# A change to a kernel

A Trainium2 kernel in Tile. Each change is traced through the code before it is run; then its result is given, and at the end why.

## The inputs

From the reference program:

~~~python
kernel_name = 'mk_prb_d2_jaxref_r8_b16a71'
~~~

The reference program's inputs, by name, type and shape:

~~~text
L0_attn_x: float32 [16, 256, 256]
L0_attn_w_qkv: float32 [768, 256]
L0_attn_w_swiglu: float32 [2048, 256]
L0_attn_w_out: float32 [256, 1024]
L0_ffn_gate_w: float32 [256, 32]
L0_ffn_e_bias: float32 [32]
L0_ffn_Wu: float32 [32, 256, 128]
L0_ffn_Wd: float32 [32, 128, 256]
L0_ffn_Wsu: float32 [256, 512]
L0_ffn_Wsd: float32 [512, 256]
L1_attn_Wq_w: float32 [256, 256]
L1_attn_Wq_b: float32 [256]
L1_attn_Wo_w: float32 [256, 256]
L1_attn_Wo_b: float32 [256]
L1_attn_rms_w: float32 [256]
L1_ffn_gate_w: float32 [8, 256]
L1_ffn_gate_b: float32 [8]
L1_ffn_w1: bfloat16 [8, 176, 256]
L1_ffn_w2: bfloat16 [8, 256, 176]
L1_ffn_w3: bfloat16 [8, 176, 256]
L1_ffn_sw1: bfloat16 [176, 256]
L1_ffn_sw2: bfloat16 [256, 176]
L1_ffn_sw3: bfloat16 [176, 256]
~~~

## The kernel

This version passes the check below. Parts that the changes do not touch are left out, as marked.

~~~python
from contextlib import ExitStack
import concourse.bass as bass
import concourse.tile as tile
from concourse import mybir
from concourse._compat import with_exitstack
F32 = mybir.dt.float32
I32 = mybir.dt.int32
BF16 = mybir.dt.bfloat16
F32R = mybir.dt.float32r
U32 = mybir.dt.uint32
AF = mybir.ActivationFunctionType
ALU = mybir.AluOpType
AX = mybir.AxisListType
PSUM = bass.MemoryType.PSUM
P = 128
D = 256
KC = D // P
B, S = 16, 256
T = B * S
GT = 512
NG = T // GT
TT = GT // P
# ... lines 23 to 26 left out
SI = 512
NSI = SI // P
H, DK = 16, 16
HW = 32
HC = H * HW // P
E1, I1, TOPK1 = 8, 176, 2
HI = I1 // 2
W1 = 2 * KC * I1 + 2 * D
ET = 256
ES = ET // P
MT = -(-((T * TOPK0 + E0 * (P - 1)) // P) // ES)
MT1 = (T * TOPK1 + E1 * (ET - 1)) // ET
LN_EPS = 1e-5
RMS_EPS = 1.1920929e-07
NEG = -1e30
ROOT_BITS = 0x1FBD1DF5
C_ID, C_COS, C_SIN, C_QS, C_LT, C_IOTA = 0, 128, 160, 192, 193, 209
C_ROW, C_NHALF, C_EBASE, C_TOK = 241, 242, 243, 275
C_HALVES = C_TOK + T // P
C_END = C_HALVES + ES
C_TRI, C_ONE, C_MASK, C_ALL = C_END, C_END + P, C_END + 2 * P, C_END + 3 * P
# ... lines 48 to 59 left out
    both = np.concatenate([cos, cos], 1).reshape(2, P, DK)
# ... lines 61 to 73 left out
E = mybir.EngineType
class Weave:
    HOP = 0.15
    def __init__(self, room):
        self.free = {r: [(0.0, i) for i in range(n)] for r, n in room.items()}
        self.clock = {}
        self.events = {}
        self.ready = []
        self.parked = {}
        self.left = 0
    def add(self, gen, key, pace=0.0, begin=0.0):
        self.left += 1
        self.advance([key, pace, begin, None, gen, {}])
    def advance(self, s):
        s[3] = next(s[4], None)
        if s[3] is None:
            self.left -= 1
        else:
            self.park(s)
    def park(self, s):
        for e in s[3][2].get("need", ()):
            if e not in self.events:
                self.parked.setdefault(e, []).append(s)
                return
            s[2] = max(s[2], self.events[e])
        self.ready.append(s)
    def happen(self, e, t):
        self.events[e] = t
        for s in self.parked.pop(e, ()):
            self.park(s)
    def begins(self, s, first):
        eng, _, o = s[3]
        t = max(s[2], self.clock.get(eng, 0.0))
        get = list(o.get("get", ()))
        for i, r in enumerate(get):
            if "|" in r:
                ts = [(max(t, min(self.free[a])[0]), a) for a in r.split("|") if self.free[a]]
                ts = [x for x in ts if not self.behind(s, x[1], x[0], first)]
                if not ts:
                    return None
                get[i] = min(ts, key=lambda x: x[0])[1]
        for r in set(get):
            n = get.count(r)
            f = self.free[r]
            if len(f) < n:
                return None
            t = max(t, sorted(f)[n - 1][0])
        if any(self.behind(s, r, t, first) for r in get):
            return None
        return t, get
    def behind(self, s, r, t, first):
        return r in first and s[0] > first[r][0] and t >= first[r][1]
# ... lines 126 to 166 left out
def step(eng, cost, **o):
    return eng, cost, o
# ... lines 169 to 171 left out
    tc: tile.TileContext,
    x, w_qkv, w_sw, w_out, gate0, e_bias, wud, wsu, wsd,
    wq, gate1, bq, wo, wo_by_rows, bo, rms_w, gate_b, we1, ws1,
    consts, pads, out,
):
    nc = tc.nc
    def in_groups(ap):
        return ap.rearrange("(g t p) d -> g p t d", p=P, t=TT)
    def kc_rows(ap):
        return ap.rearrange("(k p) n -> p k n", p=P)
    const = ctx.enter_context(tc.tile_pool(name="const", bufs=1))
    wres = ctx.enter_context(tc.tile_pool(name="wres", bufs=1))
    work = ctx.enter_context(tc.tile_pool(name="work", bufs=2))
    ps = ctx.enter_context(tc.tile_pool(name="ps", bufs=1, space=PSUM))
    dram = ctx.enter_context(tc.tile_pool(name="dram", bufs=1, space=bass.MemoryType.DRAM))
    NW = 7
    BIG, MID, BANKS = 20, 14, 8
    w = Weave(
        dict(
            big=BIG, mid=MID, s=BANKS, o0=2, o1=1, up=1, pT=2, aT0=1, aT1=1,
            unit=2, weigh=2, xr=3, w=NW, mt=2, wc=4, rt=1, pp=2, rt1=1, chunk=4, mix1=2,
            at0=1, at1=1, xr1=3, w1r=3, w1b=3,
        )
    )
    def big(shape, name, dtype=F32):
        return work.tile(shape, dtype, tag="big", name=name, bufs=BIG)
    def mid(shape, name, dtype=F32):
        return work.tile(shape, dtype, tag="mid", name=name, bufs=MID)
    banks = [ps.tile([P, GT], F32, name=f"bank{i}") for i in range(BANKS)]
    def bank(shape, i=0):
        n = shape[1] if len(shape) == 2 else shape[1] * shape[2]
        ap = banks[w.ids["s"][i]][: shape[0], :n]
        return ap if len(shape) == 2 else ap.rearrange("p (a b) -> p a b", a=shape[1])
    def few(shape, name, dtype=F32, bufs=2):
        return work.tile(shape, dtype, tag=name, name=name, bufs=bufs)
    cst = const.tile([P, C_END], F32, name="cst")
    ident = cst[:, C_ID : C_ID + P]
    nhalf = cst[:, C_NHALF : C_NHALF + 1]
    g0_t = const.tile([P, KC, E0], F32, name="g0")
    eb_t = const.tile([P, E0], F32, name="eb")
    tri_r = const.tile([P, P], F32R, name="tri_r")
    ones_r = const.tile([P, P], F32R, name="ones_r")
    ones = ones_r.bitcast(F32)
    tri_b = const.tile([P, P], BF16, name="tri_b")
    ones_b = const.tile([P, P], BF16, name="ones_b")
    ident_b = const.tile([P, P], BF16, name="ident_b")
    mask_b = const.tile([P, 2 * P], BF16, name="mask_b")
    wq_t = const.tile([P, KC, D], F32, name="wq")
    g1_t = const.tile([P, KC, E1], F32, name="g1")
    wo_t = const.tile([P, KC, D], F32, name="wo")
    bq_t = const.tile([P, D], F32, name="bq")
    bo_t = const.tile([P, D], F32, name="bo")
    rw_t = const.tile([P, KC], F32, name="rw")
    gb_t = const.tile([P, E1], F32, name="gb")
    wqkvsu_t = wres.tile([P, KC, 3 * D + SI], F32, tag="wA", name="wqkvsu")
    wsw_t = wres.tile([P, KC, 2 * F0], F32, tag="wB", name="wsw")
    wdn_t = wres.tile([P, NF0 + NSI, D], F32, tag="wC", name="wdn")
    ws1_t = wres.tile([P, W1], F32R, tag="ws1", name="ws1")
    late = {}
    vones = [const.tile([P, 2, H, HW], F32, name=f"vones{i}") for i in range(2)]
    tops = [const.tile([P, H, 3], F32, name=f"tops{i}") for i in range(2)]
    peaks = const.tile([P, 2, P], F32, name="peaks")
    turned = [const.tile([P, 2, H, HW], F32, name=f"turned{i}") for i in range(2)]
    rows_d = dram.tile([T, D], F32, name="rows_d")
    res_d = dram.tile([T, D], F32, name="res_d")
    mid_d = dram.tile([T, D], F32, name="mid_d")
    rows1_d = dram.tile([T, D], F32, name="rows1_d")
    res1_d = dram.tile([T, D], F32, name="res1_d")
    mid1_d = dram.tile([T, D], F32, name="mid1_d")
    xg, og, rdg, resg, midg, rd1g, res1g, mid1g = (
        in_groups(a) for a in (x, out, rows_d, res_d, mid_d, rows1_d, res1_d, mid1_d)
    )
    xnT_d = dram.tile([NG, P, KC * GT], F32, name="xnT_d")
    we1r = we1.rearrange("(e p) n -> e p n", p=P)
    class Layer:
        def __init__(self, n, e, k, rows):
            self.n, self.e, self.k, self.rows = n, e, k, rows
            m = NG * TT * k
            self.nk = TT * k
            self.firsts = const.tile([P, m], F32, name=f"firsts{n}")
            self.at_u = const.tile([P, m], U32, name=f"at_u{n}")
            self.slots = const.tile([P, m], U32, name=f"slots{n}")
            self.pairs = const.tile([P, m, 2], I32, name=f"pairs{n}")
            self.count = const.tile([P, e], BF16, name=f"count{n}")
            self.perm = dram.tile([e * T, 2], I32, name=f"perm{n}")
            self.scattered = []
        def group(self, ap, g):
            return ap[:, g * self.nk : (g + 1) * self.nk]
    L0, L1 = Layer(0, E0, TOPK0, P), Layer(1, E1, TOPK1, ET)
    y0 = dram.tile([MT * ET, D], F32, name="y0")
    y0r = y0.rearrange("(m s p) d -> m p s d", p=P, s=ES)
    y1 = dram.tile([TOPK1 * T + MT1 * ET, D], F32, name="y1")
    y1g = y1[: TOPK1 * T, :].rearrange("(k g t p) d -> g k p t d", p=P, t=TT, k=TOPK1)
    wudr = wud.rearrange("(e p) n -> e p n", p=P)
    def load(name, lat, dst, src, eng=None):
        return name, lat, dst, src, eng
    def loads(items):
        for name, lat, dst, src, eng in items:
            yield step("POOL" if eng else "SP", 0.8 if eng else 0.5, lat=lat, aside=True, gives=[name])
            (eng or nc.sync).dma_start(dst, src)
    def matmul_k(ps_ap, lhs, rhs):
        for k in range(KC):
            nc.tensor.matmul(ps_ap, lhsT=lhs(k), rhs=rhs(k), start=(k == 0), stop=(k == KC - 1))
    def one_hot(fi, n, name):
        m = fi.shape[1]
        oh = mid([P, m, n], name)
        nc.vector.tensor_tensor(
            oh,
            cst[:, C_IOTA : C_IOTA + n].unsqueeze(1).to_broadcast([P, m, n]),
            fi.unsqueeze(2).to_broadcast([P, m, n]),
            ALU.is_equal,
        )
        return oh
    RUSH = 40.0
    xs, xns, xnTs, rss = {}, {}, {}, {}
    def norms(xt, key, need=lambda t: []):
# ... lines 288 to 297 left out
        rstd = few([P, TT], "rstd")
        nc.gpsimd.tensor_tensor(rstd, var, nhalf.to_broadcast([P, TT]), ALU.pow)
        yield step("DVE", 0.14)
        off = few([P, TT], "nmr")
# ... lines 302 to 314 left out
        nc.vector.tensor_scalar(ms, ms, RMS_EPS, None, ALU.add)
        yield step("POOL", 0.95, aside=True, rush=RUSH, gives=[("rs", key)])
        rss[key] = few([P, TT], "rs", bufs=NG)
        nc.gpsimd.tensor_tensor(rss[key], ms, nhalf.to_broadcast([P, TT]), ALU.pow)
    yTs, oTs = {}, {}
    def fetch(g):
        yield step("SP", 0.4, get=["big"], lat=(3.0, 9.0)[g] if g < 2 else 14.0, gives=[("x", g)])
        xs[g] = big([P, TT, D], "x")
        nc.sync.dma_start(xs[g], xg[g])
    def prep(g):
# ... lines 325 to 327 left out
        xn = xns[g]
        yield step("SP", 0.4, aside=True, lat=2.5, gives=[("rows", g)])
        nc.sync.dma_start(rdg[g], xn)
        for k in range(KC):
            yield step("PE", 0.6, get=["s"] + (["big"] if k == 0 else []))
            if k == 0:
                xnT = xnTs[g] = big([P, KC, GT], "xnT")
            tp = bank([P, TT, P])
            for t in range(TT):
                nc.tensor.transpose(tp[:, t, :], xn[:, t, k * P : (k + 1) * P], ident)
            flat = tp.rearrange("p t n -> p (t n)")
            if k % 2:
# ... lines 340 to 350 left out
    def route(g):
        yield step("PE", 3.0, get=["s", "rt"], need=[("xnT", g), "gate0"])
        xnT = xnTs[g]
        lg = bank([P, TT, E0])
        for t in range(TT):
            matmul_k(
# ... lines 357 to 359 left out
        sc = few([P, TT, E0], "sc", bufs=1)
        nc.scalar.activation(sc, lg, AF.Exp, scale=-1.0)
        yield step("DVE", 0.96)
        nc.vector.tensor_scalar(sc, sc, 1.0, None, ALU.add)
        nc.vector.reciprocal(sc, sc)
        yield step("DVE", 0.26)
        sfc = few([P, TT, E0], "sfc", bufs=1)
        nc.vector.tensor_tensor(sfc, sc, eb_t.unsqueeze(1).to_broadcast([P, TT, E0]), ALU.add)
        g8 = few([P, TT * NGR, 8], "g8", bufs=1)
        grp = sfc.rearrange("p t (g e) -> p (t g) e", g=NGR)
        for i in range(TT * NGR):
            if i % 4 == 0:
                yield step("DVE", 0.52)
            nc.vector.max(g8[:, i, :], grp[:, i, :])
        yield step("DVE", 0.7)
        gs = few([P, TT, NGR], "gs", bufs=1)
        nc.vector.tensor_tensor(
            gs.rearrange("p t g -> p (t g)"), g8[:, :, 0], g8[:, :, 1], ALU.add
        )
        four = [P, TT, NGR, NGR]
        rival = gs.unsqueeze(2).to_broadcast(four)
        own = gs.unsqueeze(3).to_broadcast(four)
        ge = few(four, "ge", bufs=1)
        gt = few(four, "gt", bufs=1)
        nc.vector.tensor_tensor(ge, rival, own, ALU.is_ge)
        nc.vector.tensor_tensor(gt, rival, own, ALU.is_gt)
        yield step("DVE", 0.7)
        lt = cst[:, C_LT : C_LT + 16].unsqueeze(1).to_broadcast([P, TT, 16])
        gef, gtf = (a.rearrange("p t i j -> p t (i j)") for a in (ge, gt))
        nc.vector.tensor_tensor(gef, gef, lt, ALU.mult)
        nc.vector.tensor_tensor(gtf, gtf, gef, ALU.max)
        rank = few([P, TT * NGR], "rank", bufs=1)
        nc.vector.tensor_reduce(rank, gt.rearrange("p t i j -> p (t i) j"), AX.X, ALU.add)
        yield step("DVE", 0.7)
        nc.vector.tensor_scalar(rank, rank, TOPG - 0.5, None, ALU.is_lt)
        nc.vector.tensor_tensor(
            grp, grp, rank.unsqueeze(2).to_broadcast([P, TT * NGR, 8]), ALU.mult
        )
        nc.vector.tensor_scalar(sfc, sfc, 0.0, None, ALU.add)
# ... lines 399 to 401 left out
        for t in range(TT):
            yield step("DVE", 0.3)
            nc.vector.max(m8[:, t, :], sfc[:, t, :])
            nc.vector.max_index(i8[:, t, :], m8[:, t, :], sfc[:, t, :])
        yield step("DVE", 0.78, get=["mid"])
# ... lines 407 to 410 left out
        nc.vector.tensor_reduce(
            sel, oh.rearrange("p (t k) n -> p t n k", k=TOPK0), AX.X, ALU.add
        )
        yield from placed(L0, g, oh, sel, sc)
        yield step("DVE", 0.7, put=["rt"], gives=[("at", 0, g)])
        wk3 = L0.group(L0.pairs.bitcast(F32)[:, :, 1], g).rearrange("p (t k) -> p t k", k=TOPK0)
        ws = few([P, TT], "ws")
        nc.vector.tensor_reduce(ws, wk3, AX.X, ALU.add)
        nc.vector.tensor_scalar(ws, ws, 1e-20, None, ALU.add)
        nc.vector.reciprocal(ws, ws)
        nc.vector.tensor_scalar(ws, ws, 2.5, None, ALU.mult)
        nc.vector.tensor_tensor(wk3, wk3, ws.unsqueeze(2).to_broadcast([P, TT, TOPK0]), ALU.mult)
    def placed(la, g, oh, sel, weights):
        k, e, n = la.k, la.e, la.nk
# ... lines 425 to 434 left out
        for t in range(TT):
            to = la.count if t == TT - 1 else past[:, t + 1, :]
            nc.vector.tensor_tensor(to, past[:, t, :], selb[:, t, :], ALU.add)
        yield step("PE", 0.35, get=["s"])
        rk = bank([P, TT, e])
        flat = lambda a: a.rearrange("p t n -> p (t n)")
        nc.tensor.matmul(flat(rk), lhsT=tri_b, rhs=flat(selb), start=True, stop=False)
        nc.tensor.matmul(flat(rk), lhsT=ones_b, rhs=flat(past), start=False, stop=True)
        yield step("DVE", 0.26, put=["s"])
        at = few([P, TT, e], f"at{la.n}", bufs=1)
        ebase = cst[:, C_EBASE : C_EBASE + e].unsqueeze(1).to_broadcast([P, TT, e])
        nc.vector.tensor_tensor(at, rk, ebase, ALU.add)
        four = [P, TT, k, e]
        yield step("DVE", 0.13 + 0.6 * slow, get=["mid"])
        oa = mid([P, n, e], "oa")
        oa4 = oa.rearrange("p (t k) n -> p t k n", k=k)
        nc.vector.tensor_tensor(oa4, oh4, at.unsqueeze(2).to_broadcast(four), ALU.mult)
        yield step("DVE", 0.35 + 0.6 * slow, put=["mid"])
        pl = few([P, n], f"pl{la.n}")
        nc.vector.tensor_reduce(pl, oa, AX.X, ALU.add)
        nc.vector.tensor_copy(la.group(la.at_u, g), pl)
        yield step("DVE", 0.13 + 0.6 * slow)
        nc.vector.tensor_tensor(oh4, oh4, weights.unsqueeze(2).to_broadcast(four), ALU.mult)
        yield step("DVE", 0.13 + 0.6 * slow, put=["mid"])
        nc.vector.tensor_reduce(
            la.group(la.pairs.bitcast(F32)[:, :, 1], g), oh, AX.X, ALU.add
        )
    apart = few([P, 1], "apart", bufs=1)
# ... lines 463 to 481 left out
    def place(la):
        e, ev = la.e, la.n
        nu, rb = ET // la.rows, T // la.rows
        eid = la.eid = few([1, nu * P], "eid" if ev else "to", I32, bufs=1)
        who = la.who = few([P, ES, P], "who", U32, bufs=1)
        share = la.share = few([P, ES, P], "share", bufs=1)
        base = few([P, e], f"base{ev}", bufs=1)
        yield step("PE", 0.3, get=["s"], need=[("count", ev, NG - 1)] + (["tiles0"] if ev else []))
        tot = bank([P, e])
        nc.tensor.matmul(tot, lhsT=ones_b, rhs=la.count, start=True, stop=True)
        yield step("DVE", 0.43, put=["s"])
        ni = few([P, e], f"ni{ev}", I32, bufs=1)
        nc.vector.tensor_scalar(ni, tot, float(la.rows - 1), None, ALU.add)
        nc.vector.tensor_scalar(ni, ni, la.rows.bit_length() - 1, None, ALU.arith_shift_right)
        tiles = few([P, e], f"tiles{ev}", bufs=1)
# ... lines 497 to 508 left out
        row = lambda j: cst[:, C_ROW + j : C_ROW + j + 1] if nu == 1 else cst[:, C_HALVES + j :][:, :1]
# ... lines 510 to 512 left out
        ecol = few([P, nu], f"ecol{ev}", bufs=1)
        nc.vector.tensor_reduce(ecol, past, AX.X, ALU.add)
        nc.vector.tensor_scalar(ecol, ecol, float(e - 1), None, ALU.min)
        yield step("PE", 0.4, get=["s"], aside=True)
        erow = bank([1, nu * P])
        for j in range(nu):
            nc.tensor.matmul(
                erow[:, j * P : (j + 1) * P], lhsT=ecol[:, j : j + 1], rhs=ident,
                start=True, stop=True,
            )
        blk = few([P, nu], f"blk{ev}", bufs=1)
        for j in range(nu):
            yield step("DVE", 0.78)
            own = few([P, e], f"own{ev}", bufs=1)
            col, b1 = ecol[:, j : j + 1], blk[:, j : j + 1]
            nc.vector.tensor_scalar(own, cst[:, C_IOTA : C_IOTA + e], col, None, ALU.is_equal)
            nc.vector.tensor_tensor(own, own, base, ALU.mult)
            nc.vector.tensor_reduce(b1, own, AX.X, ALU.add)
            nc.vector.tensor_tensor(b1, row(j), b1, ALU.subtract)
            nc.vector.scalar_tensor_tensor(b1, col, float(rb), b1, ALU.mult, ALU.add)
# ... lines 533 to 538 left out
        if ev:
            yield step("SP", 0.4, get=["mid"], aside=True, lat=3.0)
            pad = mid([P, ES, P], "pad")
            nc.sync.dma_start(pad.rearrange("p s m -> p (s m)"), pads)
        for j in range(nu):
# ... lines 544 to 555 left out
            for s in la.scattered:
                tc.add_manual_dep(
# ... lines 558 to 566 left out
        yield step("PE", 0.9, get=["s"], put=["mid"])
        wt = bank([P, 2 * ES, P])
        for i in range(2 * ES):
            nc.tensor.transpose(
                wt[:, i, :], who_f[:, i // ES, i % ES * P : (i % ES + 1) * P], ident
            )
        if ev:
            yield step("DVE", 0.78)
            to = la.to = few([P, ES, P], "to", U32, bufs=1)
            nc.vector.scalar_tensor_tensor(pad, wt[:, :ES, :], 0.0, pad, ALU.is_equal, ALU.mult)
            nc.vector.scalar_tensor_tensor(to, wt[:, :ES, :], -1.0, pad, ALU.add, ALU.add)
            yield step("DVE", 0.39, put=["mid"], gives=[("who", ev)])
            nc.vector.tensor_scalar(who, to, T - 1, None, ALU.bitwise_and)
        else:
            yield step("DVE", 0.39, gives=[("who", ev)])
# ... lines 582 to 593 left out
        for g in range(NG):
# ... lines 595 to 598 left out
            yield step("DVE", 0.13 + 0.6 * slow)
            nc.vector.tensor_tensor(oh, oh, base.unsqueeze(1).to_broadcast([P, n, e]), ALU.mult)
            yield step("DVE", 0.43 + 0.6 * slow, put=["mid"], gives=[("slots", ev, g)])
            off = few([P, n], f"off{ev}")
# ... lines 603 to 608 left out
    w_ring = work.tile([P, 3, 2 * I0 + D], F32, tag="pT", name="w_ring", bufs=2)
    xr_ring = work.tile([P, 3, ES * D], F32, tag="pT", name="xr_ring", bufs=2)
# ... lines 611 to 615 left out
    def fetch_w():
        for m in range(MT):
            for i in range(ES):
                yield step("SP", 1.3, get=["w"], need=[("eid", 0)], lat=0.0)
                w_at[m, i] = w.ids["w"][0]
                c = i * P + m
                v = nc.sync.value_load(L0.eid[0:1, c : c + 1], min_val=0, max_val=E0 - 1)
                nc.sync.dma_start(wslots[w_at[m, i]], wudr[v])
                yield step("DMA", 0.85, lat=2.0, gives=[("w", m, i)], aside=True)
# ... lines 625 to 692 left out
    def lane(j, n):
        for m in range(j, MT, n):
            yield from expert_tile(m)
# ... lines 696 to 798 left out
    def opened(o, turn, n, need=()):
        yield step("PE", 0.0, get=[turn] + ["s"] * n, need=need, gives=[("o", o)])
        oTs[o] = [bank([P, 2, D], j) for j in range(n)]
        o_ids[o] = [("s", i) for i in w.ids["s"]]
    U0, US = NF0 // 2, NSI // 2
    def two_chunks(w_of, rhs):
        ap = bank([P, 2, S], w_of[1])
        for i in range(2):
            for k in range(KC):
                nc.tensor.matmul(
                    ap[:, i, :], lhsT=w_of[0](i, k), rhs=rhs[:, k, :],
                    start=(i == 0 and k == 0), stop=(i == 1 and k == KC - 1),
                )
        return ap
    def down0(g, b, c, h):
        into((g, b), [U0 + US], [(h[:, i, :], wdn_t[:, c + i, :]) for i in range(2)])
    def gated(g, b, f):
        need = [("yT", g, b), ("o", (g, b)), "wsw"]
        yield step("PE", 1.72, get=["unit", "s", "s"], need=need)
        yT = yTs[g, b]
        at = lambda first: lambda i, k: wsw_t[:, k, first + (2 * f + i) * P :][:, :P]
# ... lines 820 to 833 left out
    def shared(g, b, f):
        yield step("PE", 1.72, get=["unit", "s"], need=[("xnT", g), ("o", (g, b)), "wsu"])
        at = lambda i, k: wqkvsu_t[:, k, 3 * D + (2 * f + i) * P :][:, :P]
        u = two_chunks((at, 0), xnTs[g][:, :, b * S : (b + 1) * S])
        yield step("ACT", 0.53, get=["mid"], put=["s", "unit"])
        h = mid([P, 2, S], "hs")
        nc.scalar.activation(h, u, AF.Relu)
        yield step("ACT", 0.53)
        nc.scalar.activation(h, h, AF.Square)
        yield step("PE", 1.72, put=["mid"], need=["wsd"], gives=[("dn", g, b, U0 + f)])
        down0(g, b, NF0 + 2 * f, h)
    def onto(o, turn, r, need, after):
        yield step("DVE", 0.0, need=need)
        n = len(oTs[o])
        for j in range(n):
            yield step("DVE", 0.61, put=[o_ids[o][j]] + ([turn] + after if j == n - 1 else []))
            rows = r[:, 2 * j : 2 * j + 2, :]
            nc.vector.tensor_tensor(rows, rows, oTs[o][j], ALU.add)
# ... lines 852 to 856 left out
        need = [("dn", g, b, c) for c in range(U0 + US)]
# ... lines 858 to 866 left out
    def late_ring():
        need = [("u", g, b, f) for g in range(NG) for b in range(GT // S) for f in range(U0)]
        need += [("dn", g, b, f) for g in range(NG) for b in range(GT // S) for f in range(U0 + US)]
        yield step("PE", 0.0, need=need, gives=["ring1"])
        late["b"] = wres.tile([P, 3, W1], BF16, tag="wC", name="w1_b")
        late["w"] = wres.tile([P, 3, W1], F32R, tag="wB", name="w1_ring")
    def scaled():
        for k in range(KC):
            yield step("DVE", 0.26, need=["wq", "rms_w"], gives=["wqs"] if k else [])
            nc.vector.tensor_scalar(
                wq_t[:, k, :], wq_t[:, k, :], rw_t[:, k : k + 1], None, ALU.mult
            )
    def heads():
        for i in range(2):
            yield step("ACT", 0.53, need=["tiles0"])
            nc.scalar.copy(
                vones[i][:, :, :, DK:].rearrange("p j h w -> p (j h) w"),
                ones[:, : HW - DK].unsqueeze(1).to_broadcast([P, 2 * H, HW - DK]),
            )
        for i in range(2):
# ... lines 887 to 893 left out
    def chosen(g):
        for k in range(TOPK0):
            for t in range(TT):
                yield step(
                    "POOL", 1.17, get=["big"] if t == 0 else [], lat=3.5, aside=True,
                    need=["tiles0", ("slots", 0, g), ("mix1", g)], gives=[("y", g, k)] if t == TT - 1 else [],
                )
# ... lines 901 to 909 left out
    def combine(g):
        need = [("x1", g, b) for b in range(GT // S)] + ["tiles0"]
# ... lines 912 to 918 left out
        xn = xns[NG + g]
        yield step("SP", 0.4, aside=True, lat=2.5, gives=[("rows1", g)])
        nc.sync.dma_start(rd1g[g], xn)
        for k in range(KC):
            yield step("PE", 0.6, get=["s"] + (["big"] if k == 0 else []))
            if k == 0:
                xnT = big([P, KC, GT], "xnT1")
            tp = bank([P, TT, P])
            for t in range(TT):
                nc.tensor.transpose(tp[:, t, :], xn[:, t, k * P : (k + 1) * P], ident)
            yield step("ACT", 0.53, put=["s"])
            nc.scalar.copy(xnT[:, k, :], tp.rearrange("p t n -> p (t n)"))
        yield step("SP", 0.4, aside=True, lat=2.5, gives=[("xnT1", g)])
        nc.sync.dma_start(xnT_d[g], xnT.rearrange("p k n -> p (k n)"))
        yield step("DVE", 1.06, aside=True)
        nc.vector.tensor_tensor(xt, xt, xn, ALU.add)
        yield step("DVE", 1.06, aside=True, need=["bo"])
        nc.vector.tensor_tensor(xt, xt, bo_t.unsqueeze(1).to_broadcast([P, TT, D]), ALU.add)
        yield step("PE", 2.0, get=["s"], need=["gate1"])
        lg = bank([P, TT, E1])
        for t in range(TT):
            matmul_k(
# ... lines 941 to 947 left out
    def route1(g):
# ... lines 949 to 953 left out
        yield step("ACT", 0.26)
        nc.scalar.activation(e, e, AF.Exp, scale=-1.0)
        yield step("DVE", 0.43)
        nc.vector.tensor_scalar(u, e, 1.0, None, ALU.add)
# ... lines 958 to 968 left out
        sp = few(n, "sp", bufs=1)
        nc.vector.scalar_tensor_tensor(sp, lg, 0.0, l, ALU.max, ALU.add)
        root = few(n, "root", bufs=1)
        bits = root.bitcast(I32)
# ... lines 973 to 982 left out
        key = few(n, "key", bufs=1)
        nc.vector.tensor_tensor(key, sp, gb_t.unsqueeze(1).to_broadcast(n), ALU.add)
        m8 = few([P, TT, 8], "r0m8", bufs=1)
        i8 = few([P, TT, 8], "r0i8", U32, bufs=1)
        for t in range(TT):
            yield step("DVE", 0.3)
            nc.vector.max(m8[:, t, :], key[:, t, :])
            nc.vector.max_index(i8[:, t, :], m8[:, t, :], key[:, t, :])
        yield step("DVE", 0.35)
# ... lines 992 to 995 left out
        nc.vector.tensor_tensor(
            oh,
            cst[:, C_IOTA : C_IOTA + E1].unsqueeze(1).to_broadcast([P, TT * k, E1]),
            fi.unsqueeze(2).to_broadcast([P, TT * k, E1]),
            ALU.is_equal,
        )
        yield step("DVE", 0.17)
        sel = few(n, "r1sel", bufs=1)
        nc.vector.tensor_reduce(
            sel, oh.rearrange("p (t k) n -> p t n k", k=k), AX.X, ALU.add
        )
        yield from placed(L1, g, oh, sel, sp)
        yield step("DVE", 0.0, put=["rt1"], gives=[("at", 1, g)])
    def fetch_w1(m):
        yield step("SP", 1.5, get=["w1b"], need=[("eid", 1), "ring1"], lat=3.0)
        v = nc.sync.value_load(L1.eid[0:1, m : m + 1], min_val=0, max_val=E1 - 1)
        nc.sync.dma_start(late["b"][:, m % 3, :], we1r[v])
        yield step("ACT", 1.07, get=["w1r"], put=["w1b"], gives=[("w1", m)])
        nc.scalar.copy(late["w"][:, m % 3, :], late["b"][:, m % 3, :])
# ... lines 1015 to 1030 left out
    def up1(wt, which, c):
        return lambda k: wt[:, (2 * k + which) * I1 + c * HI :][:, :HI]
    def down1(wt, c):
        return wt[:HI, 2 * KC * I1 + c * D :][:, :D]
    y1_written, y1_ins = [], []
    def expert_tile1(m):
        yield step("PE", 0.6, get=["s"], need=[("xr1", m)], put=["xr1", "mid"])
        tp = bank([P, KC, ET])
        for k in range(KC):
            for i in range(ES):
                nc.tensor.transpose(
                    tp[:, k, i * P : (i + 1) * P], xr1[m][:, i, k * P : (k + 1) * P], ident
                )
        yield step("ACT", 0.53, get=["mid"])
# ... lines 1045 to 1050 left out
        for which in range(2):
# ... lines 1052 to 1056 left out
            wt = late["w"][:, m % 3, :]
            h = bank([HI, 2, ET])
            for c in range(2):
                w_c = up1(wt, which, c)
                n = 2 * KC
                for i in range(n):
                    nc.tensor.matmul(
                        h[:, c, :],
                        lhsT=w_c(i // 2),
# ... lines 1066 to 1084 left out
        yield step("PE", 0.95, get=["s"], put=["mid", "mid", "w1r"])
        o = bank([P, ES, D])
        for i in range(ES):
            for c in range(2):
                for j, h in enumerate((hi, lo)):
                    nc.tensor.matmul(
                        o[:, i, :],
                        lhsT=h[:, c, i * P : (i + 1) * P],
# ... lines 1093 to 1102 left out
        for i in range(ES):
# ... lines 1104 to 1109 left out
            ins = nc.gpsimd.indirect_dma_start(
                out=y1,
                out_offset=bass.IndirectOffsetOnAxis(ap=L1.to[:, i, m : m + 1], axis=0),
                in_=y[:, i, :],
                in_offset=None,
# ... lines 1115 to 1119 left out
    def lane1(j, n):
        for m in range(j, MT1, n):
            yield from expert_tile1(m)
    LAST = NG - 1, GT // S - 1
    def rows_of(r):
        return slice(HW * r, HW * (r + 1))
    qks = {}
    def room(g):
        yield step(
            "SP", 0.4, get=[f"aT{g % 2}", "big", "big", "big"], need=[("xnT1", g)], lat=3.5,
            gives=[("room", g)],
        )
        aTs[g] = [big([P, 2, GT], "aT") for _ in range(2)]
        xnT = xnTs[NG + g] = big([P, KC, GT], "xnT2")
        nc.sync.dma_start(xnT.rearrange("p k n -> p (k n)"), xnT_d[g])
    def half(g):
        yield step("SP", 0.4, get=["big"] * 3, need=[("xnT1", g), ("po", g, 1, 0)], lat=3.5)
        xnT = big([P, KC, GT], "xnT3")
        hi, lo = halves[g] = [big([P, KC, GT], n, F32R) for n in ("xnhi", "xnlo")]
        nc.sync.dma_start(xnT.rearrange("p k n -> p (k n)"), xnT_d[g])
        for k in range(KC):
            yield step("ACT", 0.53)
            nc.scalar.copy(hi[:, k, :], xnT[:, k, :])
            yield step("DVE", 0.65, put=["big"] * k, gives=[("n1", g)] if k else [])
            nc.vector.tensor_tensor(
                lo[:, k, :], xnT[:, k, :], hi[:, k, :].bitcast(F32), ALU.subtract
            )
    def project(g, b):
# ... lines 1148 to 1153 left out
        for j in range(2):
            t = 2 * b + j
            yield step("PE", 0.95, get=["s"])
            pq = bank([P, D])
            matmul_k(pq, lambda k: xnT[:, k, t * P : (t + 1) * P], lambda k: wq_t[:, k, :])
            last = ("pq", g, 1 - b) in w.events and j == 1
# ... lines 1160 to 1164 left out
                vo[:, j, :, :DK],
                pq.rearrange("p (h d) -> p h d", d=DK),
                rs[:, t : t + 1],
                bq_t.rearrange("p (h d) -> p h d", d=DK),
                ALU.mult,
                ALU.add,
            )
        hd = DK // 2
        whole, half = [P, 2, H, DK], [P, 2, H, hd]
        cos, sin = (
            cst[:, c : c + 2 * DK].rearrange("p (j d) -> p j d", d=DK).unsqueeze(2)
            for c in (C_COS, C_SIN)
        )
        r3 = tu[:, :, :, HC : HC + DK]
        yield step("DVE", 0.74)
        nc.vector.tensor_tensor(r3, vo[:, :, :, :DK], cos.to_broadcast(whole), ALU.mult)
        yield step("DVE", 0.52, get=["mid"])
        tmp = mid(whole, "tmp")
        nc.vector.tensor_tensor(
            tmp[:, :, :, :hd], vo[:, :, :, hd:DK], sin[:, :, :, :hd].to_broadcast(half), ALU.mult
        )
        yield step("DVE", 0.39)
        nc.vector.tensor_tensor(
            tmp[:, :, :, hd:], vo[:, :, :, :hd], sin[:, :, :, hd:].to_broadcast(half), ALU.mult
        )
        yield step("DVE", 0.65, put=["mid"])
        nc.vector.tensor_tensor(r3, r3, tmp, ALU.add)
        for two in range(HC // 2):
            yield step("PE", 0.6, get=["s"] + (["big", "big"] if two == 0 else []))
            if two == 0:
                kT, qT = qks[g, b] = [big([P, HC, S], n) for n in ("kT", "qT")]
            tp = flip(tu, two)
            cs = slice(2 * two, 2 * two + 2)
            yield step("ACT", 0.53, aside=True, gives=[("kT", g, b, two)])
            nc.scalar.copy(kT[:, cs, :], tp)
            yield step("ACT", 0.62, put=["s"], gives=[("qT", g, b, two)])
            nc.scalar.activation(qT[:, cs, :], tp, AF.Identity, scale=cst[:, C_QS : C_QS + 1])
    def flip(src, two):
        flat = src.rearrange("p j h w -> p j (h w)")
        tp = bank([P, 2, S])
        for i in range(2):
            c = (2 * two + i) * P
            for j in range(2):
                nc.tensor.transpose(tp[:, i, j * P : (j + 1) * P], flat[:, j, c : c + P], ident)
        return tp
    def masked(four, lhsT, rhs):
        for s in four:
            ends = s.rearrange("p (i n) -> p i n", n=P)[:, 0::2, :]
            nc.tensor.matmul(ends, lhsT=lhsT, rhs=rhs, start=False, stop=True)
    def maxima(g, b, c):
        need = [("kT", g, b, c // 2), ("qT", g, b, c // 2)]
        yield step("PE", 1.4, get=["s"] * 4, need=need)
        kT, qT = qks[g, b]
        four = [bank([P, 3 * P], r) for r in range(4)]
        for i in range(2):
            n = (i + 1) * P
            for r in range(4):
                nc.tensor.matmul(
                    four[r][:, i * P : i * P + n],
                    lhsT=qT[rows_of(r), c, i * P : (i + 1) * P],
                    rhs=kT[rows_of(r), c, :n],
                    start=(i == 0),
                    stop=False,
                )
        masked(four, ident_b, mask_b)
        for r in range(4):
            yield step("DVE", 0.48, put=["s"], gives=[("max", g, b, c)] if r == 3 else [])
            nc.vector.tensor_reduce(
                tops[b][:, c * 4 + r, :],
                four[r].rearrange("p (i n) -> p i n", n=P),
                AX.X,
                ALU.max,
            )
    def shifts(g, b):
        for two in range(HC // 2):
            yield step("DVE", 0.43, need=[("max", g, b, 2 * two + i) for i in range(2)])
            hs = slice(8 * two, 8 * two + 8)
            to = lambda j: peaks[:, j, :].rearrange("p (r w) -> p w r", w=HW)[
                :, 2 * two : 2 * two + 2, :
            ]
            of = lambda i: tops[b][:, hs, i].rearrange("p (c r) -> p c r", r=4)
            nc.vector.tensor_copy(to(0), of(0))
            nc.vector.tensor_tensor(to(1), of(1), of(2), ALU.max)
            yield step("PE", 0.35, get=["s"])
            tp = bank([P, S])
            for j in range(2):
                nc.tensor.transpose(tp[:, j * P : (j + 1) * P], peaks[:, j, :], ident)
            yield step("DVE", 0.61, put=["s"], gives=[("mT", g, b, two)])
            qT = qks[g, b][1][:, 2 * two : 2 * two + 2, :]
            nc.vector.tensor_tensor(
                qT, qT, tp.unsqueeze(1).to_broadcast([P, 2, S]), ALU.add
            )
    def weigh(g, b, c):
        yield step("PE", 1.0, get=["weigh"] + ["s"] * 4, need=[("mT", g, b, c // 2)])
        kT, mT = qks[g, b]
        four = [bank([P, 3 * P], r) for r in range(4)]
        for i in range(2):
            q, n = (0, 2 * P) if i == 0 else (2 * P, P)
            for r in range(4):
                nc.tensor.matmul(
                    four[r][:, q : q + n],
                    lhsT=kT[rows_of(r), c, i * P : (i + 1) * P],
                    rhs=mT[rows_of(r), c, i * P :],
                    start=(i == 0),
                    stop=(i == 1),
                )
        for r in range(4):
            yield step("ACT", 0.44, get=[] if r else ["pT"], put=["s"])
            if r == 0:
                pT = work.tile([P, 3, 4, P], F32, tag="pT", name="pT", bufs=2)
            nc.scalar.activation(
                pT[:, :, r, :], four[r].rearrange("p (b n) -> p b n", n=P), AF.Exp
            )
        yield step("POOL", 1.0, rush=RUSH)
        ends_of = pT.rearrange("p n r q -> p n (r q)")[:, 0::2, :].rearrange("p n (r q) -> p n r q", r=4)
        nc.gpsimd.affine_select(
            out=ends_of, in_=ends_of, pattern=[[0, 2], [0, 4], [1, P]],
            compare_op=ALU.is_ge, fill=0.0, base=0, channel_multiplier=-1,
        )
        ends = (g, b) == LAST
        yield step("PE", 1.7 if ends else 0.8, get=["s"] * (1 + ends), put=["pT", "weigh"])
        at_o = w.ids["s"]
        outs = [(bank([P, S], n), n) for n in range(1 + ends)]
        for o, n in outs:
            for i in range(2):
                for r in range(4):
                    nc.tensor.matmul(
                        o[rows_of(r), i * P :],
                        lhsT=ones[:, :HW] if n else vones[b][:, i, c * 4 + r, :],
                        rhs=pT[:, 2 * i : i + 2, r, :],
                        start=(i == 0),
                        stop=(i == 1),
                    )
        o, to = outs[0][0], aTs[g][c % 2][:, c // 2, b * S : (b + 1) * S]
        if ends:
            yield step("DVE", 1.65, get=["mid"], put=[("s", at_o[1])])
            over = mid([P, S], "over")
            nc.vector.reciprocal(over, outs[1][0])
            yield step("DVE", 0.36, put=["mid", ("s", at_o[0])], gives=[("po", g, b, c)])
            nc.vector.tensor_tensor(to, o, over, ALU.mult)
            return
        yield step("ACT", 0.35, put=["s"], gives=[("po", g, b, c)])
        nc.scalar.copy(to, o)
    def shares(g, b):
        yield step(
            "SP", 1.1, need=[("po", g, b, c) for c in range(HC)], lat=2.0,
            put=["big", "big", f"at{b}"], gives=[("packed", g, b)] if (g, b) == LAST else [],
        )
        if (g, b) == LAST:
            return
        aT, cols = aTs[g], slice(b * S, (b + 1) * S)
        sums = dram.tile([H, S], F32, tag="sums", name="sums", bufs=2)
        heads_of = sums.rearrange("(k c r) q -> c r k q", c=2, r=4)
        for c in range(2):
            nc.sync.dma_start(heads_of[c], aT[c][DK::HW, :, cols])
        for c in range(2):
            if c == 0:
                yield step(
                    "SP", 2.4, get=[] if b else ["big"], need=[("aP", g)] if b else [], aside=True,
                    gives=[] if b else [("aP", g)],
                )
# ... lines 1326 to 1328 left out
            else:
                yield step("SP", 2.4, aside=True, lat=2.3, gives=[("packed", g, b)])
            for r in range(4):
                j = (4 * c + r) * DK
                nc.sync.dma_start(aP[j : j + DK, :, :], aT[c][HW * r : HW * r + DK, :, cols])
            if c == 0:
# ... lines 1335 to 1341 left out
                over_d = dram.tile([H, S], F32, tag="over", name="over", bufs=2)
# ... lines 1343 to 1352 left out
    def unpacked(g):
        need = [("packed", g, b) for b in range(GT // S)]
        yield step("PE", 0.0, need=need, put=[f"aT{g % 2}", "big", "big"])
    NC1 = 2
    def n_of(g):
        return [NC1 + KC, NC1 + (HC if g == LAST[0] else KC)]
    def attended(g):
        ends = g == LAST[0]
        for i in range(KC):
            yield step(
                "PE", 0.9 if ends else 1.75,
                need=[("o", NG + g), ("aT", g, 0), "wo"] + [("aT", g, 1)] * (not ends),
                put=["big"] if i == KC - 1 else [], gives=[("dn1", g, NC1 + i)],
            )
            into(NG + g, n_of(g), [(aPs[g][:, i, :], wo_t[:, i, :])], [0] if ends else None)
        if ends:
            for c in range(HC):
                yield step(
# ... lines 1371 to 1374 left out
    def wo_rows():
        yield step("SP", 0.4, get=["big"], need=[("po", LAST[0], 0, HC - 1)], lat=4.0, gives=["wo_rows"])
        late["wo"] = big([P, HC, D], "wo_rows")
        nc.sync.dma_start(late["wo"], wo_by_rows.rearrange("(c p) n -> p c n", p=P))
    def chunk(g, c):
        hs = []
        yield step("PE", 0.95, get=["chunk", "up", "s"], need=[("n1", g), "ws1", ("po", g, 1, 1 if g == LAST[0] else HC - 1)])
        for which in range(2):
            if which:
                yield step("PE", 0.95, aside=True, get=["s"], put=["up"], gives=[("h3", g, c)])
            h = bank([HI, GT])
            w_c = up1(ws1_t, which, c)
            n = 2 * KC
            for i in range(n):
                nc.tensor.matmul(
                    h,
                    lhsT=w_c(i // 2),
# ... lines 1392 to 1414 left out
    LATE = NG - 1
    def added(g, r):
        for k in range(TOPK1):
# ... lines 1418 to 1420 left out
            for other in y1_ins:
                tc.add_manual_dep(
# ... lines 1423 to 1430 left out
    def closed1(g):
        need = [("res1", g)] + [("aT", g, 0)] * (g < LATE)
        yield step("SP", 0.4, get=["big"], need=need, lat=2.5)
        r = big([P, TT, D], "r1")
        nc.sync.dma_start(r, res1g[g])
        if g >= LATE:
            yield from added(g, r)
        need = [("dn1", g, c) for c in range(NC1 + KC + (HC if g == LAST[0] else 0))]
        yield from onto(NG + g, "o1", r, need, ["big", "big"])
        yield step("SP", 0.4, lat=2.5, put=["big"], gives=[("x2", g)])
        nc.sync.dma_start(og[g] if g >= LATE else mid1g[g], r)
    def finish(g):
        yield step("SP", 0.4, get=["big"], need=[("x2", g), "tiles1"], lat=2.5)
        r = big([P, TT, D], "r2")
        nc.sync.dma_start(r, mid1g[g])
        yield from added(g, r)
        yield step("SP", 0.4, lat=2.5, need=[("fin", g)], put=["big"])
        nc.sync.dma_start(og[g], r)
    w.add(fetch(0), -100)
    w.add(
        loads([
            load("cst", 3.5, cst, consts[:, :C_END]),
        ]), -99,
    )
    few3 = mid([P, 3, P], "tris")
    w.add(
        loads([
            load("gate0", 4.0, g0_t, kc_rows(gate0)),
            load("tris", 4.5, few3.rearrange("p i n -> p (i n)"), consts[:, C_END:]),
            load("wqkv", 6.0, wqkvsu_t[:, :, : 3 * D], kc_rows(w_qkv)),
            load("e_bias", 7.0, eb_t, e_bias.partition_broadcast(P)),
        ]), -98,
    )
    w.add(fetch(1), -97)
    w.add(
        loads([
            load("wsw", 16.0, wsw_t, kc_rows(w_sw)),
            load("w_out", 20.0, wdn_t[:, :NF0, :], kc_rows(w_out)),
            load("wsu", 22.0, wqkvsu_t[:, :, 3 * D :], kc_rows(wsu)),
            load("wsd", 24.0, wdn_t[:, NF0:, :], kc_rows(wsd)),
        ]), -96,
    )
    def start():
        yield step("DVE", 0.0, get=["mid"])
        tri, one, mask = (few3[:, i, :] for i in range(3))
        yield step("DVE", 0.3, need=["tris", "cst"])
        nc.vector.tensor_copy(tri_r, tri)
        nc.vector.tensor_copy(ones_r, one)
        yield step("DVE", 0.3)
        nc.vector.tensor_copy(tri_b, tri)
        nc.vector.tensor_copy(ones_b, one)
        yield step("DVE", 0.7, put=["mid"])
        nc.vector.tensor_copy(ident_b, ident)
        for i in range(2):
            nc.vector.tensor_copy(mask_b[:, i * P : (i + 1) * P], mask)
        yield step("DVE", 0.17)
        for la in (L0, L1):
            nc.vector.tensor_copy(
                la.pairs[:, :, 0].rearrange("p (t k) -> p t k", k=la.k),
                cst[:, C_TOK : C_TOK + NG * TT].unsqueeze(2).to_broadcast([P, NG * TT, la.k]),
            )
            if la is L1:
                for k in range(TOPK1):
                    col = la.pairs[:, :, 0].rearrange("p (t k) -> p t k", k=la.k)[:, :, k]
                    nc.vector.tensor_scalar(col, col, k * T + 1, None, ALU.add)
            nc.vector.memset(la.count, 0.0)
        yield step("POOL", 0.45, get=["mid"])
        zero = mid([P, 2 * 64], "zero", I32)
        nc.gpsimd.memset(zero, 0)
        yield step("SP", 0.4, put=["mid"], lat=6.0)
        for la in (L0, L1):
            n = la.e * T // P // 64
            nc.sync.dma_start(
                la.perm.rearrange("(p n f) o -> p n (f o)", p=P, n=n),
                zero.unsqueeze(1).to_broadcast([P, n, 2 * 64]),
            )
    w.add(start(), -50)
    for g in range(2, NG):
        w.add(fetch(g), 5 * g - 20)
    DENSE = [0, 10, 20] + [34 + 4 * i for i in range(NG - 3)]
    for g in range(NG):
        w.add(prep(g), 5 * g - 40 if g < 2 else 5 * g - 16, 0.1)
        w.add(route(g), 5 * g - 14, 0.1)
        w.add(spread(L0, g), 5 * g - 10, 0.3)
        for b in range(GT // S):
            at = DENSE[g] + 5 * b
            early = at - 10 if g else -40 + b
            for t in (2 * b, 2 * b + 1):
                w.add(mix_tile(g, t), early, 0.2)
            w.add(mix(g, b), early, 0.1)
            w.add(opened((g, b), "o0", 1, [("yT", g, b)]), at)
            for f in range(U0):
                w.add(gated(g, b, f), at + f * 0.8)
            for f in range(US):
                w.add(shared(g, b, f), at + (U0 + f) * 0.8)
            w.add(closed(g, b), at + 5)
    w.add(place(L0), 23)
    first, each = 24.0, 10 / MT
    w.add(fetch_w(), first - 3, each / 2)
    for m in range(MT):
# ... lines 1531 to 1548 left out
    for g in range(NG):
        early = max(DENSE[g] + 9, 34) + 0.5 * g
        w.add(chosen(g), early)
        w.add(combine(g), early, 0.1)
        w.add(route1(g), early + 2, 0.1)
        w.add(spread(L1, g), early + 4)
        at = 38 + 10 * g
        w.add(room(g), at - 6)
        for b in range(GT // S):
            ab = at + 4.5 * b
            w.add(project(g, b), ab)
            for c in range(HC):
                w.add(maxima(g, b, c), ab + 1 + c * 0.8)
                w.add(weigh(g, b, c), ab + 5 + c * 0.8)
            w.add(shifts(g, b), ab + 4.5)
            w.add(shares(g, b), ab + 8)
# ... lines 1565 to 1584 left out
def kernel(**inputs):
# ... lines 1586 to 1590 left out
    def expert1(w1, w3, w2):
        up = np.concatenate([w1.T, w3.T], 1).reshape(KC, P, 2 * I1).transpose(1, 0, 2)
        down = np.zeros((P, 2, D), w2.dtype)
        down[:HI] = w2.T.reshape(2, HI, D).transpose(1, 0, 2)
        return np.concatenate([up.reshape(P, -1), down.reshape(P, -1)], 1)
    def rows_apart(wo):
        apart = np.zeros((H, HW, D), wo.dtype)
        apart[:, :DK] = wo.reshape(H, DK, D)
        return apart.reshape(H * HW, D)
# ... lines 1600 to 1632 left out
    }
    nc = bacc.Bacc("TRN2", target_bir_lowering=False, num_devices=1)
    sent, args = {}, []
    for name, v in arrays.items():
        v = np.ascontiguousarray(v)
        sent[f"in_{name}"] = v
        args.append(
            nc.dram_tensor(f"in_{name}", v.shape, mybir.dt.from_np(v.dtype), kind="ExternalInput").ap()
        )
    args.append(nc.dram_tensor("out", (T, D), F32, kind="ExternalOutput").ap())
# ... lines 1643 to 1647 left out
~~~

## The check

Each version is built for the chip and then run in the instruction-level simulator with its race detector on. The run must end, and the outputs must be finite and agree with the reference within bounds. A version can fail by a data race, a semaphore race, a deadlock, NaN or inf, wrong values, a read of memory that it has not written, or a refusal by the build. The simulator fills memory that was never written with NaN and refuses most reads of bytes that still belong to an earlier tile. Tile gives a tile its slot at its first write; tiles of one tag take their slots in the order in which the code first writes them, while other ready work may be reordered; a deadlock over slots is found when the kernel is built.

## Change 1, to the kernel above

~~~diff
--- before.py
+++ after.py
@@ -215,7 +215,7 @@
     tri_b = const.tile([P, P], BF16, name="tri_b")
     ones_b = const.tile([P, P], BF16, name="ones_b")
     ident_b = const.tile([P, P], BF16, name="ident_b")
-    mask_b = const.tile([P, 2 * P], BF16, name="mask_b")
+    mask_b = const.tile([P, 4 * P], BF16, name="mask_b")
     wq_t = const.tile([P, KC, D], F32, name="wq")
     g1_t = const.tile([P, KC, E1], F32, name="g1")
     wo_t = const.tile([P, KC, D], F32, name="wo")
@@ -1207,31 +1207,34 @@
             for j in range(2):
                 nc.tensor.transpose(tp[:, i, j * P : (j + 1) * P], flat[:, j, c : c + P], ident)
         return tp
-    def masked(four, lhsT, rhs):
-        for s in four:
-            ends = s.rearrange("p (i n) -> p i n", n=P)[:, 0::2, :]
-            nc.tensor.matmul(ends, lhsT=lhsT, rhs=rhs, start=False, stop=True)
     def maxima(g, b, c):
         need = [("kT", g, b, c // 2), ("qT", g, b, c // 2)]
-        yield step("PE", 1.4, get=["s"] * 4, need=need)
+        yield step("PE", 1.4, get=["s"] * 3, need=need)
         kT, qT = qks[g, b]
-        four = [bank([P, 3 * P], r) for r in range(4)]
+        one, *twos = [bank([P, 4 * P], r) for r in range(3)]
         for i in range(2):
             n = (i + 1) * P
             for r in range(4):
+                to = twos[r // 2][:, r % 2 * n : (r % 2 + 1) * n] if i else one[:, r * n : (r + 1) * n]
                 nc.tensor.matmul(
-                    four[r][:, i * P : i * P + n],
+                    to,
                     lhsT=qT[rows_of(r), c, i * P : (i + 1) * P],
                     rhs=kT[rows_of(r), c, :n],
-                    start=(i == 0),
+                    start=(r % 2 == 0 if i else r == 0),
                     stop=False,
                 )
-        masked(four, ident_b, mask_b)
-        for r in range(4):
-            yield step("DVE", 0.48, put=["s"], gives=[("max", g, b, c)] if r == 3 else [])
+        nc.tensor.matmul(one, lhsT=ident_b, rhs=mask_b, start=False, stop=True)
+        for two in twos:
+            ends = two.rearrange("p (r n) -> p r n", r=2)[:, :, P:]
+            nc.tensor.matmul(ends, lhsT=ident_b, rhs=mask_b[:, : 2 * P], start=False, stop=True)
+        top = tops[b][:, c * 4 : c * 4 + 4, :]
+        yield step("DVE", 0.62, put=["s"])
+        nc.vector.tensor_reduce(top[:, :, 0:1], one.rearrange("p (r n) -> p r n", r=4), AX.X, ALU.max)
+        for i, two in enumerate(twos):
+            yield step("DVE", 0.62, put=["s"], gives=[("max", g, b, c)] if i else [])
             nc.vector.tensor_reduce(
-                tops[b][:, c * 4 + r, :],
-                four[r].rearrange("p (i n) -> p i n", n=P),
+                top[:, 2 * i : 2 * i + 2, 1:],
+                two.rearrange("p (r i n) -> p r i n", r=2, i=2),
                 AX.X,
                 ALU.max,
             )
@@ -1255,26 +1258,32 @@
                 qT, qT, tp.unsqueeze(1).to_broadcast([P, 2, S]), ALU.add
             )
     def weigh(g, b, c):
-        yield step("PE", 1.0, get=["weigh"] + ["s"] * 4, need=[("mT", g, b, c // 2)])
+        yield step("PE", 1.0, get=["weigh"] + ["s"] * 3, need=[("mT", g, b, c // 2)])
         kT, mT = qks[g, b]
-        four = [bank([P, 3 * P], r) for r in range(4)]
+        *twos, one = [bank([P, 4 * P], r) for r in range(3)]
         for i in range(2):
-            q, n = (0, 2 * P) if i == 0 else (2 * P, P)
+            n = (2 - i) * P
             for r in range(4):
+                to = one[:, r * n : (r + 1) * n] if i else twos[r // 2][:, r % 2 * n : (r % 2 + 1) * n]
                 nc.tensor.matmul(
-                    four[r][:, q : q + n],
+                    to,
                     lhsT=kT[rows_of(r), c, i * P : (i + 1) * P],
                     rhs=mT[rows_of(r), c, i * P :],
-                    start=(i == 0),
-                    stop=(i == 1),
+                    start=(r == 0 if i else r % 2 == 0),
+                    stop=(r == 3 if i else r % 2 == 1),
                 )
-        for r in range(4):
-            yield step("ACT", 0.44, get=[] if r else ["pT"], put=["s"])
-            if r == 0:
+        for i in range(3):
+            yield step("ACT", 0.57, get=[] if i else ["pT"], put=["s"])
+            if i == 0:
                 pT = work.tile([P, 3, 4, P], F32, tag="pT", name="pT", bufs=2)
-            nc.scalar.activation(
-                pT[:, :, r, :], four[r].rearrange("p (b n) -> p b n", n=P), AF.Exp
-            )
+            if i < 2:
+                nc.scalar.activation(
+                    pT[:, :2, 2 * i : 2 * i + 2, :],
+                    twos[i].rearrange("p (r n q) -> p n r q", r=2, n=2),
+                    AF.Exp,
+                )
+            else:
+                nc.scalar.activation(pT[:, 2, :, :], one.rearrange("p (r q) -> p r q", r=4), AF.Exp)
         yield step("POOL", 1.0, rush=RUSH)
         ends_of = pT.rearrange("p n r q -> p n (r q)")[:, 0::2, :].rearrange("p n (r q) -> p n r q", r=4)
         nc.gpsimd.affine_select(
@@ -1481,7 +1490,7 @@
         nc.vector.tensor_copy(ones_b, one)
         yield step("DVE", 0.7, put=["mid"])
         nc.vector.tensor_copy(ident_b, ident)
-        for i in range(2):
+        for i in range(4):
             nc.vector.tensor_copy(mask_b[:, i * P : (i + 1) * P], mask)
         yield step("DVE", 0.17)
         for la in (L0, L1):
~~~

### Trace

1. The diff, hunk by hunk.
   - `mask_b` grows from `[P, 2 * P]` to `[P, 4 * P]` BF16, in pool `const`.
   - `masked` is removed. `maxima` takes 3 units of `s` instead of 4. Banks are `one` (index 0) and `twos` (indices 1 and 2), each `[P, 512]` fp32. Flags, mask matmuls and the reductions into `tops[b]` change.
   - `weigh` takes 3 units, with `*twos, one`. Flags change, and three activations fill `pT` instead of four.
   - `start` fills four blocks of `mask_b`.

2. `mask_b` storage and fill. The growth is 512 bytes per partition, and the total cannot be formed from the printed lines. The loop `for i in range(4)` writes columns 0:128, 128:256, 256:384 and 384:512 from `mask`. Every column that `rhs=mask_b` reads is therefore written, under the same name. The source slot `few3` is still read only in `start`, before the next `mid` tile in code order.

3. Is the count of `s` units still balanced? `maxima` gets 3. It puts one at the reduction of `one` and one at each of two `twos`, making 3. `weigh` gets 3 and puts one at each of `i = 0, 1, 2`. The release order matches the read order: indices 0, 1, 2 in both. `begins` and `run` are partly left out, but the counts agree. The bookkeeping closes.

4. Shapes and layout in `maxima`. For i = 0, n = 128, so r = 0..3 write `one` columns 0:128, 128:256, 256:384 and 384:512. For i = 1, n = 256, so r = 0 writes `twos[0]` 0:256, r = 1 writes `twos[0]` 256:512, and r = 2, 3 do the same in `twos[1]`. 512 fp32 values are 2048 bytes, exactly one bank. For i = 0 the diagonal block is the whole block of each head, so masking all 512 columns of `one` is right. For i = 1 it is keys 128:256, and `[:, :, P:]` selects columns 128:256 and 384:512. The moving operand `mask_b[:, : 2 * P]` has 256 columns, equal to 2 x 128.

5. Do the flags lose a partial sum? In `one`, only r = 0 has `start=True`, and it clears the written bits of the bank over all four quadrants, since M = 128. The columns of r = 1..3 then have clear bits and are overwritten. In `twos[0]`, r = 0 clears and r = 1 overwrites its own columns. The mask matmuls use `start=False` and add where bits are set. Taken in issue order, the values are right.

6. Reductions. `one` as `[P, 4, 128]` goes to `top[:, :, 0:1]`, 4 results per partition at index 0 of each head. `two` as `[P, 2, 2, 128]` goes to `top[:, 2i:2i+2, 1:]`, 4 results at indices 1 and 2. `shifts` reads `of(0)`, `of(1)` and `of(2)` with the old meaning. Each instruction has one PSUM input and an SBUF output, which is legal for VectorE.

7. Layout in `weigh`. For i = 0, n = 256: r = 0, 1 go to `twos[0]` and r = 2, 3 to `twos[1]`, with queries 0:256. For i = 1, n = 128: r = 0..3 go to `one`. The old `pT[:, 0:2, r, :]` held the first key half and `pT[:, 2, r, :]` the second. The new `"p (r n q) -> p n r q"` into `pT[:, :2, 2 * i : 2 * i + 2, :]` puts (r, n, q) at the same place. `pT[:, 2, :, :]` takes `one`. All 12 blocks of 128 are written before `affine_select`. Starts are at r = 0 and r = 2 for the `twos` and r = 0 for `one`, so each bank is cleared once, before its other columns are written.

8. Which part of the array does each matmul use? `lhsT=qT[rows_of(r), c, ...]` and `rhs=kT[rows_of(r), c, :n]`, with `slice(HW * r, HW * (r + 1))` and HW = 32, start at partitions 0, 32, 64 and 96. Each has K = 32 and M = 128. They are four distinct row tiles: (0,0), (32,0), (64,0) and (96,0).

9. Can two row tiles now write one bank at the same time? Before, `four[r]` tied bank r to row tile r for both i, so neighbouring matmuls r and r + 1 went to different banks. Now in `maxima`, i = 0, the four neighbouring PE instructions write the same bank `one` from row tiles 0, 32, 64 and 96. In i = 1, r = 0 and r = 1 share `twos[0]`, and r = 2 and r = 3 share `twos[1]`. No instruction of another engine and no full-height matmul stands between them.

10. The rule for such a pair. The Trainium skill's PSUM page states that different row tiles cannot access one bank at the same time, that the chip does not arbitrate, and that two such writes into one bank x quadrant raise a collision; it measured the error at 4 or more fp32 columns per matmul. Here the columns number 128 or 256, and M = 128 touches all four quadrants for every r. Disjoint columns do not help, since the conflict is by bank and quadrant.

11. Is the overlap real, or does queue order stop it? The TensorE page states that row tiles of different row groups run concurrently, with starts about 4 ns apart, while a single matmul of N = 128 streams for over 50 ns. Starts and completions stay in program order, but the execution spans overlap. In-order completion does not separate the writes.

12. Does anything insert a wait? Both instructions are on TensorE and both target the tile `bank{i}`. Tile's dependencies leave two TensorE instructions in one bank to queue order alone, which is not enough across row tiles. The code adds no manual dependency between them. Nothing closes this.

13. The same in `weigh`. For i = 0, `twos[0]` takes row tiles 0 and 32 back to back, and `twos[1]` takes 64 and 96. For i = 1, `one` takes all four. The mask matmuls have K = 128 and occupy every row group, so they are a different case from the concurrent r pairs. The later output matmuls use `o[rows_of(r), ...]` with full-height K = 128. They are column tiles of one bank with disjoint partitions, which is allowed, and they are unchanged.

14. Weighing. Storage, slot counts, layout, written bits and operand shapes close. The open fault is the shared bank under different row tiles, met first in `maxima(0, 0, 0)` between r = 0 and r = 1 into `one`, and repeated in every call. It does not depend on a rare schedule, since the neighbours are issued in succession. The forecast is a PSUM bank conflict between unordered TensorE writes. The remaining doubt is whether the detector models row-tile concurrency.

Verdict before the run: it fails with a data race (chance of passing: 14 in 100).

### Result

The version failed with a data race.

~~~text
PsumBankConflict: PSUM bank conflict (core 0): PE WRITE(bank2_71) and the earlier PE WRITE(bank2_71) both use PSUM bank 2, partitions 0-31, and nothing orders them: the earlier instruction is PE instruction #2025 and engine PE is only synchronized with PE instructions through #2012. PSUM collision: two Tensor Engine matmuls from different row tiles (stationary operands at SBUF partitions 0 and 32, tiling mode 32x128) write the same PSUM bank quadrant (partitions 0-127 and 0-127) without ordering. The PE array runs different row tiles of one tiling mode concurrently; on trn2 this is NRT error 1004 (PSUM_COLLISION) at 4 or more fp32 columns per matmul and silently wrong sums at 1-2 columns.
Prior Instruction I-7904 :  PE Matmult wait:S[DVE_49]>=1193 out=[dt.float32@bank2_71_set:[[512, 128], [1, 128]]] in=[dt.float32@kT_7844_set:[[1024, 32], [1, 128]], dt.float32@qT_7845_set:[[1024, 32], [1, 128]]] start_tensor_calc=True stop_tensor_calc=False tile_size=(32, 128) tile_position=(0, 0) 
Current Instruction I-7905 :  PE Matmult out=[dt.float32@bank2_71_set+128:[[512, 128], [1, 128]]] in=[dt.float32@kT_7844_set+32768:[[1024, 32], [1, 128]], dt.float32@qT_7845_set+32768:[[1024, 32], [1, 128]]] start_tensor_calc=False stop_tensor_calc=False tile_size=(32, 128) tile_position=(32, 0) 
~~~

## Trying a fix

Step 9 found this fault: I-7904 is `maxima`'s r = 0 block in `one`, at tile position (0, 0), and I-7905 is r = 1 at (32, 0), column 128, both in PSUM bank 2. Nothing orders #2025 before it; step 13 names the same slip in `weigh`.

~~~diff
--- before.py
+++ after.py
@@ -217,4 +217,5 @@
     ident_b = const.tile([P, P], BF16, name="ident_b")
     mask_b = const.tile([P, 4 * P], BF16, name="mask_b")
+    fence = const.tile([P, 1], F32, name="fence")
     wq_t = const.tile([P, KC, D], F32, name="wq")
     g1_t = const.tile([P, KC, E1], F32, name="g1")
@@ -1224,4 +1225,6 @@
                     stop=False,
                 )
+                if (r % 2 == 0) if i else (r < 3):
+                    nc.vector.tensor_copy(fence, to[:, :1])
         nc.tensor.matmul(one, lhsT=ident_b, rhs=mask_b, start=False, stop=True)
         for two in twos:
@@ -1273,4 +1276,6 @@
                     stop=(r == 3 if i else r % 2 == 1),
                 )
+                if (r < 3) if i else (r % 2 == 0):
+                    nc.vector.tensor_copy(fence, to[:, :1])
         for i in range(3):
             yield step("ACT", 0.57, get=[] if i else ["pT"], put=["s"])
~~~

Each `tensor_copy` waits for the block just written. Tile's serializing of two engines in one bank makes the next row tile wait for that copy, so the writes are ordered through VectorE. Five copies a call cover every shared bank, with three banks and the packed reads kept. Risks are the few bytes of `fence`, a refused read before the group's stop, and dependencies tracked by columns instead of by bank. The patch should more likely pass than fail. Chance of passing: 77 in 100.

The patched version stopped with an error in the simulator.

~~~text
RuntimeError: Attempt to read from psum tensor bank2_71 but that data is in the middle of an accumulation group. 
~~~

### A second try, on top of the first

The first try's patch fell short: its cause is not refuted, but the fence brought a read that the simulator refuses. The first such read in code is in `maxima`, i = 0, r = 0: `one` was opened with `start=True`, every block has `stop=False`, and only the later mask matmul carries `stop=True`. `tensor_copy(fence, to[:, :1])` reads inside that group. In `weigh` the fences at i = 0, r = 0, 2 and i = 1, r = 0, 1, 2 also precede a stop. A repair must close each group before its fence. In `maxima` each block therefore takes its own start and its own mask matmul with the stop, and the fence reads the last column, which both wrote. `weigh` adds no second matmul to a block, so start and stop can both be true there.

~~~diff
--- before.py
+++ after.py
@@ -1222,13 +1222,12 @@
                     lhsT=qT[rows_of(r), c, i * P : (i + 1) * P],
                     rhs=kT[rows_of(r), c, :n],
-                    start=(r % 2 == 0 if i else r == 0),
+                    start=True,
                     stop=False,
                 )
+                nc.tensor.matmul(
+                    to[:, n - P :], lhsT=ident_b, rhs=mask_b[:, :P], start=False, stop=True
+                )
                 if (r % 2 == 0) if i else (r < 3):
-                    nc.vector.tensor_copy(fence, to[:, :1])
-        nc.tensor.matmul(one, lhsT=ident_b, rhs=mask_b, start=False, stop=True)
-        for two in twos:
-            ends = two.rearrange("p (r n) -> p r n", r=2)[:, :, P:]
-            nc.tensor.matmul(ends, lhsT=ident_b, rhs=mask_b[:, : 2 * P], start=False, stop=True)
+                    nc.vector.tensor_copy(fence, to[:, n - 1 :])
         top = tops[b][:, c * 4 : c * 4 + 4, :]
         yield step("DVE", 0.62, put=["s"])
@@ -1273,6 +1272,6 @@
                     lhsT=kT[rows_of(r), c, i * P : (i + 1) * P],
                     rhs=mT[rows_of(r), c, i * P :],
-                    start=(r == 0 if i else r % 2 == 0),
-                    stop=(r == 3 if i else r % 2 == 1),
+                    start=True,
+                    stop=True,
                 )
                 if (r < 3) if i else (r % 2 == 0):
~~~

Every fence now reads a closed group. A later `start=True` clears written bits over the bank but leaves data, and no finished block is added to again, so values hold; `erow` already fills one bank by such separate groups. The mask lands on columns 0:128 of each i = 0 block and 128:256 of each i = 1 block, as before. The remaining risk is that the first fault returns because the fence's ordering was never reached, or that mixed tiling modes conflict. Chance of passing: 82 in 100.

The patched version passed the check.

The run confirms ordered row tiles in both functions; the patched version was not run on a chip. The patch cures the fault and keeps three banks and the packed reads. It gives up overlap between row tiles in a bank and the packed mask matmuls: eight a call, not three, leaving three quarters of `mask_b` unread. "A repair must close each group" holds only for a fence that reads PSUM under this simulator. No hunk was tested alone.

## Why change 1 failed

The deciding rule is in the message and in the Trainium skill's PSUM page: TensorE writes from different row tiles of one tiling mode into one bank and quadrant collide when nothing orders them. Before the change, `four[r]` gave each row tile its own bank. The second refusal is the simulator's own: hardware allows a synchronised read inside an accumulation group. A chip would be harmed by the row-tile fault: each write has 128 or 256 columns. This kernel on a chip: not run.

The trace in hindsight. The forecast was right, and steps 8 to 12 decided it. The pair forecast in step 14 is the pair that the message names.

One side remark is false: step 3 says that `begins` and `run` are partly left out, but `begins` is printed in full, and of a `run` no line is printed. The verdict did not depend on it, since the counts of `get` and `put` come from printed lines.

The result settles the doubt in step 14: the detector does model row-tile concurrency. The conflicts that step 13 names in `weigh` follow from the same rule but were not reached by the failing run; the patched version has fences in both functions.

To carry over. When a change packs the outputs of matmuls whose operands start at different 32-row groups into fewer PSUM banks, check that matmuls from different row tiles of one tiling mode never write one bank and quadrant without a completion wait or an explicit drain between them; disjoint columns and queue order do not protect them.
